# A change to a kernel

A Trainium2 kernel in raw Bass. Each change is traced through the code before it is run; then its result is given, and at the end why.

## The inputs

From the reference program:

~~~python
kernel_name = 'mk_prb_d1_jaxref_r4_24a59b'
_drawn_inputs = setup_inputs
def setup_inputs(seed: int=0):
    np.random.seed(seed)
    _w = jnp.asarray
    def _L0_attn_setup():
        import jax, jax.numpy as jnp
        import numpy as np
        H = 16
        key = jax.random.key(seed)
        ks = jax.random.split(key, 7)
        B, L, D, d = (1, 256, 256, 256 // H)
        s = 0.02
        return {'x': jax.random.normal(ks[0], (B, L, D), jnp.float32), 'Wq': jax.random.normal(ks[1], (D, D), jnp.float32) * s, 'Wk': jax.random.normal(ks[2], (D, D), jnp.float32) * s, 'Wv': jax.random.normal(ks[3], (D, D), jnp.float32) * s, 'Wo': jax.random.normal(ks[4], (D, D), jnp.float32) * s, 'gw': jax.random.normal(ks[5], (1, d), jnp.float32) * s, 'sw': jax.random.normal(ks[6], (1, d), jnp.float32) * s}
    _L0_attn_in = _L0_attn_setup()
    def _L0_ffn_setup():
        import jax, jax.numpy as jnp
        import numpy as np
        def _bitlinear(x, w_latent):
            scale = jax.lax.stop_gradient(jnp.clip(jnp.mean(jnp.abs(w_latent), axis=1, keepdims=True), 1e-05, None))
            tern = jnp.clip(jnp.round(w_latent / scale), -1.0, 1.0)
            w = w_latent + jax.lax.stop_gradient(tern - w_latent)
            return x @ (w * scale).T
        key = jax.random.key(seed)
        ks = jax.random.split(key, 6)
        dim, hidden, rank = (256, 1024, 16)
        B, S = (4, 1024)
        x = jax.random.normal(ks[0], (B, S, dim), dtype=jnp.float32)
        w_fc = 0.02 * jax.random.normal(ks[1], (hidden, dim), dtype=jnp.float32)
        w_proj = 0.02 * jax.random.normal(ks[2], (dim, hidden), dtype=jnp.float32)
        u = 0.02 * jax.random.normal(ks[3], (hidden, rank), dtype=jnp.float32)
        v = 0.02 * jax.random.normal(ks[4], (rank, dim), dtype=jnp.float32)
        fast_b = jax.random.normal(ks[5], (rank, rank), dtype=jnp.float32)
        gate = jnp.float32(0.05)
        return {'x': x, 'fast_b': fast_b, 'w_fc': w_fc, 'w_proj': w_proj, 'u': u, 'v': v, 'gate': gate}
    _L0_ffn_in = _L0_ffn_setup()
    _d = {'L0_attn_x': _L0_attn_in['x'], 'L0_attn_Wq': _L0_attn_in['Wq'], 'L0_attn_Wk': _L0_attn_in['Wk'], 'L0_attn_Wv': _L0_attn_in['Wv'], 'L0_attn_Wo': _L0_attn_in['Wo'], 'L0_attn_gw': _L0_attn_in['gw'], 'L0_attn_sw': _L0_attn_in['sw'], 'L0_ffn_fast_b': _L0_ffn_in['fast_b'], 'L0_ffn_w_fc': _L0_ffn_in['w_fc'], 'L0_ffn_w_proj': _L0_ffn_in['w_proj'], 'L0_ffn_u': _L0_ffn_in['u'], 'L0_ffn_v': _L0_ffn_in['v'], 'L0_ffn_gate': _L0_ffn_in['gate']}
    _x0 = _d['L0_attn_x']
    _d['L0_attn_x'] = jax.random.normal(jax.random.fold_in(jax.random.key(seed), 1), (8, 1024, 256), dtype=_x0.dtype)
    del _x0
    return _d
def setup_inputs(seed=0):
    import zlib
    import numpy as np
    out = dict(_drawn_inputs(seed))
    spreads = {}
    factors = {'L0_attn_Wq': 4.262,
     'L0_attn_Wk': 4.38,
     'L0_attn_Wv': 4.216,
     'L0_attn_Wo': 4.226,
     'L0_attn_gw': 8.0,
     'L0_attn_sw': 4.544,
     'L0_ffn_fast_b': 8.0,
     'L0_ffn_u': 8.0,
     'L0_ffn_v': 8.0,
     'L0_ffn_w_fc': 8.0}
    for name, (base, spread) in spreads.items():
        noise = np.random.default_rng([zlib.crc32(name.encode()), seed]).standard_normal(out[name].shape)
        drawn = base * np.exp(spread * noise) if base else spread * noise
        out[name] = jnp.asarray(drawn.astype(out[name].dtype))
    for name, factor in factors.items():
        out[name] = (out[name] * factor).astype(out[name].dtype)
    return out
~~~

## The kernel

This version passes the check below. Parts that the changes do not touch are left out, as marked.

~~~python
from contextlib import ExitStack
import numpy as np
import concourse.bass as bass
from concourse import mybir
F32 = mybir.dt.float32
F32R = mybir.dt.float32r
F16 = mybir.dt.float16
I32 = mybir.dt.int32
ALU = mybir.AluOpType
ACT = mybir.ActivationFunctionType
AX = mybir.AxisListType
P = 128
B, L, D = 8, 1024, 256
H, HD = 16, 16
HID = 1024
RANK = 16
KT = D // P
HT = HID // P
UNIT = 256
# ... lines 20 to 26 stand in the diff
FILLS = 12
FRONT_A = (XT, VG0, VG1, CUM, QS0, QS1)
def unit_after(b, u, k):
    return b + (u + k) // NU, (u + k) % NU
def exists(b):
    return not isinstance(b, int) or 0 <= b < B
def upto(b, u, per_unit, k):
# ... lines 34 to 40 stand in the diff
        def sb(name, shape, dt=F32):
            return ctx.enter_context(nc.sbuf_tensor(name, shape, dt))
        def psum(name):
            return ctx.enter_context(nc.psum_tensor(name, [P, 512], F32))
        def sem(name):
            return ctx.enter_context(nc.semaphore(name))
        shapes_sb = sb("shapes_sb", [P, 3 * P + KT * H])
        ident_sb = shapes_sb[:, 0:P]
        causal_sb = shapes_sb[:, P:2 * P]
        same_head_sb = shapes_sb[:, 2 * P:3 * P]
        head_of_sb = shapes_sb[:, 3 * P:].rearrange("p (t h) -> p t h", t=KT)
        ident16 = sb("ident16", [P, P], F16)
        ones = sb("ones", [P, P])
        w_stage = sb("w_stage", [P, KT, WTOK])
        wtok_h = sb("wtok_h", [P, KT, WTOK], F32R)
        wtok_l = sb("wtok_l", [P, KT, WTOK], F32R)
# ... lines 57 to 64 stand in the diff
        row_max = sb("row_max", [P, 2, KT])
# ... lines 66 to 80 stand in the diff
        x_sb = sb("x_sb", [P, NU, CH, D])
        stats = sb("stats", [P, CH, 6])
# ... lines 83 to 86 left out
        guess = sb("guess", [P, 2, CH])
        newton = sb("newton", [P, 2, CH, 2])
# ... lines 89 to 94 stand in the diff
        parts = sb("parts", [P, CH, 2 * H, 4, HD], F16)
        k_stack = sb("k_stack", [P, 2, CH, PAIRS, P], F16)
        q_diag = sb("q_diag", [P, 2, CH, PAIRS, 2, P], F16)
        q_t = sb("q_t", [P, 2, CH, KT, P])
        exp_neg = sb("exp_neg", [P, CH, 2 * H])
# ... lines 100 to 102 left out
        before = sb("before", [P, 2, CH, H])
# ... lines 104 to 106 left out
        write_rec = sb("write_rec", [P, CH, H])
        write = sb("write", [P, 2, CH, H])
# ... lines 109 to 119 left out
        relu, sq = relu_sq[:, 0:2], relu_sq[:, 2:4]
        sq_h = sb("sq_h", [P, 4, 512], F32R)
        sq_l = sb("sq_l", [P, 4, 512], F32R)
        y_both = sb("y_both", [P, 4, CH, D])
        y_scaled, y_out = y_both[:, 0:2], y_both[:, 2:4]
        fc_nat = relu_sq[:].rearrange("p g n -> p (g n)").rearrange("p (t n) -> p t n", t=HT)
        pj_nat = masked[:].rearrange("p g n -> p (g n)").rearrange("p (t n) -> p t n", t=KT)
        qk_nat = y_both[:, 0:2]
        fc_below = k_stack[:, 1].rearrange("p c g n -> p (c g n)").rearrange("p (t n) -> p t n", t=HT)
# ... lines 129 to 141 stand in the diff
        fc_loaded = sem("fc_loaded")
        proj_loaded = sem("proj_loaded")
        wo_loaded = sem("wo_loaded")
        zeroed = sem("zeroed")
# ... lines 146 to 156 stand in the diff
        log_var_done = sem("log_var_done")
        guess_done = sem("guess_done")
# ... lines 159 to 161 left out
        front_full = sem("front_full")
# ... lines 163 to 165 left out
        vg_done = sem("vg_done")
# ... lines 167 to 172 left out
        exp_neg_done = sem("exp_neg_done")
# ... lines 174 to 176 left out
        log_c_done = sem("log_c_done")
        decay_done = sem("decay_done")
        write_step = sem("write_step")
        write_done = sem("write_done")
# ... lines 181 to 195 left out
        sq_done = sem("sq_done")
        sq_h_done = sem("sq_h_done")
        sq_l_done = sem("sq_l_done")
        proj_done = sem("proj_done")
        y_full = sem("y_full")
# ... lines 201 to 213 stand in the diff
            flat = v_pad[:, par, c].rearrange("p h x -> p (h x)")[:, first * 2 * HD:(first + count) * 2 * HD]
            return flat.rearrange("p (g s e) -> p g s e", s=4, e=HD)[:, :, 0:4:3, :]
        block = ctx.enter_context(nc.Block())
        @block.sync
        def _(sp):
            def load(b, u):
                if not exists(b):
                    return
                if started(upto(b, u, 1, 0) - NU):
                    sp.wait_ge(y_out_done, upto(b, u, 1, 0) - NU)
                sp.dma_start(x_sb[:, u], x_v[b * NU + u]).then_inc(x_loaded[u], 16)
            def store(b, u):
                if not exists(b):
                    return
                sp.wait_ge(y_out_done, upto(b, u, 1, 0))
                sp.dma_start(out_v[b * NU + u], y_out[:, u % 2]).then_inc(stored[u % 2], 16)
            def slot(b, u):
                load(*unit_after(b, u, 3))
# ... lines 232 to 238 stand in the diff
            load(0, 2)
            for u in range(NU):
# ... lines 241 to 250 left out
        def _(pool):
            def waits_to_normalise(b, u):
# ... lines 253 to 255 left out
                if started(upto(b, u, FILLS, XT) - 2 * FILLS):
                    pool.wait_ge(front_full, upto(b, u, FILLS, XT) - 2 * FILLS)
            def normalise(b, u):
                if not exists(b):
                    return
# ... lines 261 to 266 stand in the diff
                par = u % 2
                pool.wait_ge(write_done, upto(b, u, 1, 0))
                pool.wait_ge(vg_done, upto(b, u, CH, CH - 1))
# ... lines 270 to 291 left out
            def attn_parts(b, u, c):
# ... lines 293 to 301 left out
                nc.gpsimd.tensor_tensor(attn_l[:, u % 2, c], attn[:, c], attn_h[:, u % 2, c].bitcast(F32),
                                        ALU.subtract).then_inc(attn_l_done, 1)
                if (u, c) == (NU - 1, CH - 1):
                    nc.gpsimd.memset(state_diag[:], 0.0).then_inc(state_diag_done, 1)
            def residual(b, u):
# ... lines 307 to 310 left out
                if exists(pb):
                    pool.wait_ge(stored[u % 2], (pb * (NU // 2) + pu // 2 + 1) * 16)
# ... lines 313 to 318 stand in the diff
                values_and_decay(*nxt)
# ... lines 320 to 323 left out
            def below(nat, tiles, scales, low):
                for t in range(tiles):
                    last = nc.gpsimd.tensor_scalar(low[:, t], nat[:, t], scales[:, 2, t:t + 1], None, ALU.is_lt)
# ... lines 327 to 332 stand in the diff
            nc.gpsimd.memset(q_diag[:], 0.0).then_inc(zeroed, 1)
            pool.wait_ge(setup_v, V_FC_SCALES)
# ... lines 335 to 341 stand in the diff
            with pool.Fori(1, B - 1) as b:
                for u in range(NU):
# ... lines 344 to 348 left out
        def _(act):
            def filled(b, u, fill):
                act.wait_ge(front_full, upto(b, u, FILLS, fill))
                return front_a if fill in FRONT_A else front_b
# ... lines 353 to 369 left out
            def projected(b, u, c):
# ... lines 371 to 380 left out
                if exists(pb):
                    act.wait_ge(front_full, upto(pb, pu, FILLS, QS1))
                nc.scalar.activation(parts[:, c, :, 0, :], bank[:].rearrange("p (h e) -> p h e", e=HD),
                                     ACT.Copy).then_inc(part_h_done, 1)
                bank = filled(b, u, [VG0, VG1][c])
                nc.scalar.activation(vg[:, par, c], bank[:, 0:VG], ACT.Copy).then_inc(vg_done, 1)
            def gate_exp(b, u):
                if not exists(b):
                    return
                act.wait_ge(vg_done, upto(b, u, CH, CH - 1))
# ... lines 391 to 397 stand in the diff
                act.wait_ge(dens_done, upto(b, u, 2, 1))
                pb, pu = unit_after(b, u, -1)
                if exists(pb):
                    act.wait_ge(front_full, upto(pb, pu, FILLS, CUM))
                    act.wait_ge(before_step, upto(pb, pu, 2, 1))
                nc.scalar.activation(log_den[:], gate_den[:], ACT.Ln).then_inc(log_den_done, 1)
            def keys_stacked(b, u, c):
                if not exists(b):
                    return
                bank = filled(b, u, [KS0, KS1][c])
# ... lines 408 to 410 left out
                nc.scalar.activation(k_stack[:, u % 2, c], bank[:].bitcast(F16).rearrange("p (g n) -> p g n", g=PAIRS),
                                     ACT.Copy).then_inc(k_stack_done, 1)
            def queries_stacked(b, u, c):
                if not exists(b):
# ... lines 415 to 426 stand in the diff
                bank = filled(b, u, QT)
                nc.scalar.activation(q_t[:, u % 2], bank[:].rearrange("p (c t n) -> p c t n", c=CH, t=KT),
                                     ACT.Copy).then_inc(q_t_done, 1)
# ... lines 430 to 437 left out
            def decay_transposed(b, u):
                if not exists(b):
                    return
                bank = filled(b, u, GCT)
# ... lines 442 to 444 left out
                nc.scalar.activation(decay_t[:, u % 2], bank[:].rearrange("p (c t n) -> p c t n", c=CH, t=KT),
                                     ACT.Copy).then_inc(decay_t_done, 1)
            def squares(b, u, q):
# ... lines 448 to 451 left out
                nc.scalar.activation(relu[:, n], hid_bank[n][:], ACT.Relu).then_inc(relu_done, 1)
# ... lines 453 to 459 stand in the diff
                squares(*prev, 0)
                projected(*nxt, 1)
# ... lines 462 to 464 left out
                queries_stacked(*nxt, 0)
                squares(*prev, 1)
# ... lines 467 to 472 stand in the diff
                queries_stacked(*nxt, 1)
                decay_transposed(*nxt)
                xt_high(*after)
            def abs_sums(nat, tiles, scales, scratch):
# ... lines 477 to 499 stand in the diff
                act.wait_ge(fc_loaded, 16)
                abs_sums(fc_nat, HT, fc_scale, fc_abs)
                act.wait_ge(proj_loaded, 16)
                act.wait_ge(abs_sums_done, 1)
# ... lines 504 to 521 stand in the diff
                keys_stacked(*first, 1)
                proj_taken(1)
                queries_stacked(*first, 1)
                decay_transposed(*first)
# ... lines 526 to 528 left out
            act.dma_start(qk_nat, w_qk.rearrange("w (t p) n -> p w t n", p=P)).then_inc(heads_loaded, 16)
            act.dma_start(gates_sb[:], gates.rearrange("g p t -> p g t")).then_inc(heads_loaded, 16)
            act.dma_start(fc_nat, w_fc.rearrange("(t p) n -> p t n", p=P)).then_inc(fc_loaded, 16)
            act.dma_start(pj_nat, w_proj.rearrange("(t p) n -> p t n", p=P)).then_inc(proj_loaded, 16)
# ... lines 533 to 543 left out
        def _(dve):
            steps = [0]
            def count(ins):
                steps[0] += 1
                ins.then_inc(setup_v, 1)
            def step(ins):
                count(ins)
                dve.wait_ge(setup_v, steps[0])
            def head_scales():
# ... lines 553 to 556 left out
                dve.wait_ge(setup_pe, PE_HEAD_SUM)
# ... lines 558 to 563 left out
                nc.vector.tensor_scalar(sw_diag[:, 0], head_of_sb[:, 0], sw_col[:, 0:1], None, ALU.mult)
                count(nc.vector.tensor_scalar(sw_diag[:, 1], head_of_sb[:, 1], sw_col[:, 1:2], None, ALU.mult))
# ... lines 566 to 575 stand in the diff
                count(nc.vector.tensor_tensor(cols, cols, hid_bank[0][:].unsqueeze(1).to_broadcast([P, KT, 2 * D]),
# ... lines 577 to 585 stand in the diff
                count(nc.vector.tensor_scalar(scales[:, 2], scales[:, 0], -0.5, None, ALU.mult))
            def ternary(nat, tiles, scales, low):
                for t in range(tiles):
# ... lines 589 to 599 stand in the diff
                step(nc.vector.reciprocal(inv_proj[:], proj_scale[:]))
# ... lines 601 to 606 left out
            def set_up():
                first, second = (0, 0), (0, 1)
                nc.vector.memset(before[:], 0.0)
                stats_of(*first)
                waits_for_stats(*first)
# ... lines 612 to 614 left out
                dve.wait_ge(heads_loaded, 16 * 3)
                nc.vector.tensor_copy(ident16[:], ident_sb)
                head_scales()
# ... lines 618 to 623 stand in the diff
                assert steps[0] == V_PJ_SCALES
                xt_low(*first)
# ... lines 626 to 638 left out
                assert steps[0] == V_PJ_TERNARY
                stats_of(*second)
# ... lines 641 to 652 stand in the diff
                xt_low(*second)
                dve.wait_ge(ffn_fill, FFN_FILLS)
            def stats_of(b, u):
# ... lines 656 to 658 left out
                for c in range(CH):
                    last = nc.vector.bn_stats(stats[:, c], x_sb[:, u, c])
                last.then_inc(stats_done, 1)
# ... lines 662 to 723 left out
            def sums_before(b, u):
# ... lines 725 to 732 left out
                if u == NU - 1:
                    nc.vector.memset(before[:, 1 - par, 0], 0.0).then_inc(before_step, 1)
# ... lines 735 to 737 left out
            def clip_log(b, u):
                if not exists(b):
                    return
                dve.wait_ge(front_full, upto(b, u, FILLS, CUM))
                pb, pu = unit_after(b, u, -1)
                if exists(pb):
# ... lines 744 to 749 stand in the diff
                par = u % 2
                dve.wait_ge(decay_done, upto(b, u, 1, 0))
                nc.vector.scalar_tensor_tensor(out=write_full[:], in0=decay[:], scalar=1e-6, in1=write_den[:],
                                               op0=ALU.add, op1=ALU.mult).then_inc(write_step, 1)
                dve.wait_ge(write_step, upto(b, u, 2, 0))
                nc.vector.reciprocal(write_rec[:], write_full[:]).then_inc(write_step, 1)
                pb, pu = unit_after(b, u, -2)
# ... lines 757 to 763 stand in the diff
                nc.vector.scalar_tensor_tensor(out=decay_out[:], in0=decay[:], scalar=1e-6,
                                               in1=unscale[:].unsqueeze(1).to_broadcast([P, CH, H]),
                                               op0=ALU.add, op1=ALU.mult).then_inc(decay_out_done, 1)
# ... lines 767 to 795 left out
            def split_squares(b, u, q):
                if not exists(b):
                    return
                n = q % 2
                dve.wait_ge(sq_done, upto(b, u, 4, q))
                if started(upto(b, u, 4, q) - 4):
                    dve.wait_ge(proj_done, upto(b, u, 4, q) - 4)
                nc.vector.tensor_copy(sq_h[:, q], sq[:, n]).then_inc(sq_h_done, 1)
                dve.wait_ge(sq_h_done, upto(b, u, 4, q))
                nc.vector.tensor_tensor(sq_l[:, q], sq[:, n], sq_h[:, q].bitcast(F32), ALU.subtract).then_inc(sq_l_done, 1)
# ... lines 806 to 815 left out
            def slot(b, u):
# ... lines 817 to 836 left out
                clip_log(*nxt)
# ... lines 838 to 845 stand in the diff
            for u in range(NU):
# ... lines 847 to 854 left out
        def _(pe):
            mm = nc.tensor.matmul
            def head_products():
                pe.wait_ge(heads_loaded, 16 * 3)
                pe.wait_ge(setup_v, V_ROW_MAX)
                mm(score_bank[0][:, 0:2 * KT], same_head_sb, row_max[:].rearrange("p w t -> p (w t)"),
                   start=True, stop=True).then_inc(setup_pe, 1)
                pe.wait_ge(setup_v, V_SW_DIAG)
# ... lines 863 to 869 left out
                for t in range(KT):
# ... lines 871 to 884 stand in the diff
                        last = nc.tensor.transpose(proj_banks[i][:, j * D + o * P:j * D + o * P + P],
                                                   pj_nat[:, o, (2 * i + j) * P:(2 * i + j) * P + P], ident_sb)
                last.then_inc(ffn_fill, 1)
            def proj_scale_row():
                for o in range(KT):
                    last = mm(y_bank[:, o * P:o * P + P], pj_scale[:, 0, o:o + 1].to_broadcast([P, P]), ident_sb,
                              start=True, stop=True)
                last.then_inc(ffn_fill, 1)
            def set_up():
                first, second = (0, 0), (0, 1)
                head_products()
                tokens_t(*first)
# ... lines 897 to 925 stand in the diff
                pb, pu = unit_after(b, u, -1)
                if exists(pb):
                    pe.wait_ge(q_diag_done, upto(pb, pu, 2 * CH, 3))
                for c in range(CH):
                    pe.wait_ge(xn_done, upto(b, u, CH, c))
                    for t in range(KT):
                        at = (c * KT + t) * P
                        last = nc.tensor.transpose(front_a[:, at:at + P], xn[:, u % 2, c, t * P:t * P + P], ident_sb)
                last.then_inc(front_full, 1)
# ... lines 935 to 956 left out
            def stack_keys(b, u, c):
# ... lines 958 to 965 left out
                for g in range(PAIRS):
                    last = nc.tensor.transpose(bank[:, g * P:g * P + P],
                                               parts[:, c, H + 2 * g:H + 2 * g + 2].rearrange("p h s e -> p (h s e)"),
                                               ident16[:])
                last.then_inc(front_full, 1)
            def stack_queries(b, u, c):
                if not exists(b):
                    return
                bank = front_a[:].bitcast(F16)
                if c == 0:
# ... lines 976 to 981 stand in the diff
                                               ident16[:])
                last.then_inc(front_full, 1)
            def queries_t(b, u):
# ... lines 985 to 987 left out
                for c in range(CH):
                    for t in range(KT):
                        at = (c * KT + t) * P
                        last = nc.tensor.transpose(front_b[:, at:at + P], qk[:, u % 2, c, t * P:t * P + P], ident_sb)
                last.then_inc(front_full, 1)
            def cumulate(b, u):
                if not exists(b):
                    return
                pe.wait_ge(q_diag_done, upto(b, u, 2 * CH, 1))
# ... lines 997 to 1004 stand in the diff
                pe.wait_ge(k_stack_done, upto(b, u, CH, 1))
                pe.wait_ge(decay_rep_done, upto(b, u, 1, 0))
                for c in range(CH):
                    for t in range(KT):
                        at = (c * KT + t) * P
                        last = nc.tensor.transpose(front_b[:, at:at + P], decay_rep[:, c, t * P:t * P + P], ident_sb)
                last.then_inc(front_full, 1)
            def scores(b, u, c, g):
                if not exists(b):
                    return
                par = u % 2
# ... lines 1016 to 1045 left out
            def carried(b, u, c):
# ... lines 1047 to 1051 left out
                for t in range(KT):
                    last = mm(attn_bank[:, t * P:t * P + P], state_diag[:, t], q_t[:, u % 2, c, t],
                              start=False, stop=True, skip_group_check=True)
                last.then_inc(attn_full, 1)
            def hidden(b, u, q):
                if not exists(b):
                    return
# ... lines 1059 to 1072 stand in the diff
                    return
                if q == 0:
# ... lines 1075 to 1078 left out
                for i in range(2):
                    for c in range(CH):
                        for n, part in enumerate((sq_h, sq_l)):
                            at = i * UNIT + c * P
                            last = mm(y_bank[:, c * D:(c + 1) * D], part[:, q, at:at + P], wproj_t[:, 2 * q + i],
# ... lines 1084 to 1096 left out
            def slot(b, u):
# ... lines 1098 to 1132 left out
                attn_projected(*prev)
            set_up()
# ... lines 1135 to 1141 stand in the diff
                    slot(b, u)
            for u in range(NU):
                slot(B - 1, u)
            slot(B, 0)
def kernel(**inputs):
    import concourse.bacc as _bacc
    from concourse.bass_utils import run_bass_kernel_spmd as _run
    a = {k: np.asarray(v) for k, v in inputs.items()}
    heads = np.arange(D) // HD
# ... lines 1151 to 1161 stand in the diff
                                 axis=1).astype(np.float32),
# ... lines 1163 to 1170 left out
~~~

## The check

Each version is built for the chip and then run in the instruction-level simulator with its race detector on. The run must end, and the outputs must be finite and agree with the reference within bounds. A version can fail by a data race, a semaphore race, a deadlock, NaN or inf, wrong values, a read of memory that it has not written, or a refusal by the build. The simulator fills memory that was never written with NaN and refuses most reads of bytes that still belong to an earlier tile.

## Change 1, to the kernel above

~~~diff
--- before.py
+++ after.py
@@ -20,7 +20,8 @@
 CH = UNIT // P
 NU = L // UNIT
 PAIRS = H // 2
-VG = D + 2 * H
+LOGITS = D + RANK
+VG = LOGITS + 2 * H
 WTOK = 2 * D + VG
 EPS = 1e-5
 (XT, QK0, VG0, QK1, VG1, KS0, QS0, CUM, QT, KS1, QS1, GCT) = range(12)
@@ -34,7 +35,7 @@
     return (b * NU + u) * per_unit + k + 1
 def started(value):
     return not isinstance(value, int) or value > 0
-def gated_attention_ternary_ffn(nc, x, w_qk, w_qkv_t, wo_t, gates, low_rank, w_fc, w_proj, shapes, out):
+def gated_attention_ternary_ffn(nc, x, w_qk, w_qkvz_t, wo_t, gates, low_rank, w_fc, w_proj, shapes, out):
     x_v = x.rearrange("b l d -> (b l) d").rearrange("(t c p) d -> t p c d", c=CH, p=P)
     out_v = out.rearrange("b l d -> (b l) d").rearrange("(t c p) d -> t p c d", c=CH, p=P)
     with ExitStack() as ctx:
@@ -57,8 +58,8 @@
         wo_stage = sb("wo_stage", [P, KT, D])
         wo_h = sb("wo_h", [P, KT, D], F32R)
         wo_l = sb("wo_l", [P, KT, D], F32R)
-        wfc_h = sb("wfc_h", [P, KT, HID], F32R)
-        wfc_l = sb("wfc_l", [P, KT, HID], F32R)
+        wfc_t = sb("wfc_t", [P, KT, HID], F32R)
+        rank_w = sb("rank_w", [P, HID], F32R)
         wproj_t = sb("wproj_t", [P, HT, D], F32R)
         proj_scale = sb("proj_scale", [P, D])
         unscale = sb("unscale", [P, H])
@@ -66,15 +67,14 @@
         head_pow = sb("head_pow", [P, 2, KT])
         head_inv = sb("head_inv", [P, 2, KT])
         head_un = sb("head_un", [P, KT])
-        gates_sb = sb("gates_sb", [P, 2, KT])
-        gw_col, sw_col = gates_sb[:, 0], gates_sb[:, 1]
+        gates_sb = sb("gates_sb", [P, 3, KT])
+        gw_col, sw_col, rank_gate = gates_sb[:, 0], gates_sb[:, 1], gates_sb[:, 2, 0:1]
         sw_diag = sb("sw_diag", [P, KT, H])
-        low_rank_sb = sb("low_rank_sb", [RANK, RANK + D + HID + 1])
-        fbt_sb = low_rank_sb[:, 0:RANK]
-        v_sb = low_rank_sb[:, RANK:RANK + D]
-        ut_sb = low_rank_sb[:, RANK + D:RANK + D + HID]
-        gate_sb = low_rank_sb[:, RANK + D + HID:]
-        fbv = sb("fbv", [RANK, D])
+        low_rank_sb = sb("low_rank_sb", [RANK, 3 * RANK + HID])
+        fb_sb = low_rank_sb[:, 0:3 * RANK]
+        ut_sb = low_rank_sb[:, 3 * RANK:]
+        fc_inv = sb("fc_inv", [P, HT])
+        rank_scale = sb("rank_scale", [P, HT])
         fc_scale = sb("fc_scale", [P, 3, HT])
         pj_scale = sb("pj_scale", [P, 3, KT])
         inv_proj = sb("inv_proj", [P, D])
@@ -89,6 +89,8 @@
         rstd = sb("rstd", [P, 2, CH])
         xn = sb("xn", [P, 2, CH, D])
         xt_h = sb("xt_h", [P, NU, CH, KT, P], F32R)
+        z3 = sb("z3", [P, CH, P])
+        z_stack = sb("z_stack", [P, NU, CH * P], F32R)
         xt_l = sb("xt_l", [P, NU, CH, KT, P], F32R)
         qk = sb("qk", [P, 2, CH, 2 * D])
         vg = sb("vg", [P, 2, CH, VG])
@@ -129,13 +131,16 @@
         spare = y_both[:, 2:4].rearrange("p g c n -> p (g c n)").bitcast(F16)
         fc_abs = spare.rearrange("p (t n) -> p t n", t=HT)
         pj_below = spare.rearrange("p (t n) -> p t n", t=KT)
-        fc_diag = qk[:, 1].rearrange("p c n -> p (c n)").rearrange("p (t n) -> p t n", t=HT)
+        rank_nat = y_both[:, 0:2].rearrange("p g c n -> p (g c n)").rearrange("p (t n) -> p t n", t=HT)
         front_a = psum("front_a")
         front_b = psum("front_b")
         score_bank = [psum("score_a"), psum("score_b")]
         attn_bank = psum("attn_bank")
         hid_bank = [psum("hid_a"), psum("hid_b")]
         y_bank = psum("y_bank")
+        z3_done = sem("z3_done")
+        z_h_done = sem("z_h_done")
+        z_l_done = sem("z_l_done")
         x_loaded = [sem(f"x_loaded{i}") for i in range(NU)]
         heads_loaded = sem("heads_loaded")
         tokens_w_loaded = sem("tokens_w_loaded")
@@ -146,11 +151,10 @@
         setup_v = sem("setup_v")
         setup_pe = sem("setup_pe")
         abs_sums_done = sem("abs_sums_done")
-        fc_diag_done = sem("fc_diag_done")
         below_done = sem("below_done")
         wtok_h_done = sem("wtok_h_done")
         ffn_fill = sem("ffn_fill")
-        ffn_h_done = sem("ffn_h_done")
+        ffn_taken = sem("ffn_taken")
         stats_done = sem("stats_done")
         moments_done = sem("moments_done")
         ln_ready = sem("ln_ready")
@@ -201,13 +205,13 @@
         y_scaled_done = sem("y_scaled_done")
         y_out_done = sem("y_out_done")
         stored = [sem("stored_even"), sem("stored_odd")]
-        V_ROW_MAX, V_HEAD_SCALES, V_SW_DIAG, V_FC_SCALES, V_W_STAGE, V_SMALL_READ, V_PJ_SCALES, V_WTOK, V_FC_TERNARY = (
-            1, 5, 6, 8, 9, 12, 14, 16, 17)
-        V_PJ_TERNARY, V_FC_LOW, V_DONE = 18, 22, 27
+        V_ROW_MAX, V_HEAD_SCALES, V_SW_DIAG, V_FC_SCALES, V_FC_INV, V_W_STAGE, V_RANK_NAT, V_PJ_SCALES = (
+            1, 5, 6, 8, 10, 11, 14, 16)
+        V_WTOK, V_FC_TERNARY, V_PJ_TERNARY, V_RANK_LOW, V_DONE = 18, 19, 20, 22, 27
         PE_HEAD_SUM, PE_SMALL = 1, 2
         fc_banks = [hid_bank[0], hid_bank[1], y_bank, attn_bank]
         proj_banks = [*score_bank, *hid_bank]
-        PROJ_FILL, SCALE_ROW_FILL, FFN_FILLS = (4, 5, 7, 8), 6, 9
+        FC_FILL, RANK_FILL, PROJ_FILL, SCALE_ROW_FILL, FFN_FILLS = (0, 3, 4, 5), (1, 2), (6, 7, 9, 10), 8, 11
         def heads_bc(ap, n):
             return ap.unsqueeze(len(ap.shape)).to_broadcast([*ap.shape, n])
         def v_heads(par, c, first, count):
@@ -232,7 +236,7 @@
                 store(*unit_after(b, u, -1))
             load(0, 0)
             sp.dma_start(shapes_sb[:], shapes).then_inc(heads_loaded, 16)
-            sp.dma_start(w_stage[:, :, 0:3 * D], w_qkv_t.rearrange("(t p) n -> p t n", p=P)).then_inc(tokens_w_loaded, 16)
+            sp.dma_start(w_stage[:, :, 0:2 * D + LOGITS], w_qkvz_t.rearrange("(t p) n -> p t n", p=P)).then_inc(tokens_w_loaded, 16)
             sp.dma_start(low_rank_sb[:], low_rank).then_inc(tokens_w_loaded, 16)
             sp.dma_start(wo_stage[:], wo_t.rearrange("(t p) n -> p t n", p=P)).then_inc(wo_loaded, 16)
             load(0, 1)
@@ -261,6 +265,16 @@
                 for c in range(CH):
                     nc.gpsimd.tensor_scalar(xn[:, u % 2, c], x_sb[:, u, c], neg_mean[:, u % 2, c:c + 1],
                                             rstd[:, u % 2, c:c + 1], ALU.add, ALU.mult).then_inc(xn_done, 1)
+            def repeat_z(b, u):
+                if not exists(b):
+                    return
+                pool.wait_ge(vg_done, upto(b, u, CH, CH - 1))
+                if started(upto(b, u, FILLS, CUM) - FILLS):
+                    pool.wait_ge(front_full, upto(b, u, FILLS, CUM) - FILLS)
+                nc.gpsimd.tensor_tensor(z3[:, :, 0:3 * RANK].rearrange("p c (s k) -> p c s k", s=3),
+                                        vg[:, u % 2, :, D:LOGITS].unsqueeze(2).to_broadcast([P, CH, 3, RANK]),
+                                        ones[:, 0:CH * 3 * RANK].rearrange("p (c s k) -> p c s k", c=CH, s=3),
+                                        ALU.mult).then_inc(z3_done, 1)
             def values_and_decay(b, u):
                 if not exists(b):
                     return
@@ -313,6 +327,7 @@
                 nc.gpsimd.tensor_tensor(y_out[:, u % 2], y_scaled[:, u % 2], x_sb[:, u], ALU.add).then_inc(y_out_done, 1)
             def slot(b, u):
                 nxt, prev, after = unit_after(b, u, 1), unit_after(b, u, -1), unit_after(b, u, 2)
+                repeat_z(*nxt)
                 diagonal_state(b, u, 0)
                 attn_parts(b, u, 0)
                 waits_to_normalise(*after)
@@ -327,6 +342,7 @@
                 last.then_inc(below_done, 1)
             nc.gpsimd.memset(state_diag[:], 0.0).then_inc(zeroed, 1)
             nc.gpsimd.memset(ones[:], 1.0).then_inc(zeroed, 1)
+            nc.gpsimd.memset(z3[:], 0.0).then_inc(zeroed, 1)
             waits_to_normalise(0, 0)
             normalise(0, 0)
             nc.gpsimd.memset(v_pad[:], 0.0).then_inc(zeroed, 1)
@@ -335,7 +351,7 @@
             below(fc_nat, HT, fc_scale, fc_below)
             pool.wait_ge(setup_v, V_PJ_SCALES)
             below(pj_nat, KT, pj_scale, pj_below)
-            pool.wait_ge(zeroed, 4)
+            pool.wait_ge(zeroed, 5)
             slot(-1, NU - 1)
             for u in range(NU):
                 slot(0, u)
@@ -391,7 +407,7 @@
                 pb, pu = unit_after(b, u, -1)
                 if exists(pb):
                     act.wait_ge(dens_done, upto(pb, pu, 2, 1))
-                nc.scalar.activation(exp_neg[:], vg[:, u % 2, :, D:VG], ACT.Exp, scale=-1.0).then_inc(exp_neg_done, 1)
+                nc.scalar.activation(exp_neg[:], vg[:, u % 2, :, LOGITS:VG], ACT.Exp, scale=-1.0).then_inc(exp_neg_done, 1)
             def gate_log(b, u):
                 if not exists(b):
                     return
@@ -415,12 +431,17 @@
                     return
                 bank = filled(b, u, [QS0, QS1][c])
                 if isinstance(b, int) and b == 0 and u < 2:
-                    act.wait_ge(zeroed, 4)
+                    act.wait_ge(zeroed, 5)
                 for half in range(2):
                     rows = slice(64 * half, 64 * half + 64)
                     nc.scalar.activation(q_diag[rows, u % 2, c, :, half, :],
                                          bank[rows].bitcast(F16).rearrange("p (g n) -> p g n", g=PAIRS),
                                          ACT.Copy).then_inc(q_diag_done, 1)
+            def z_high(b, u):
+                if not exists(b):
+                    return
+                bank = filled(b, u, CUM)
+                nc.scalar.activation(z_stack[:, u], bank[:, CH * H:CH * H + CH * P], ACT.Copy).then_inc(z_h_done, 1)
             def query_t(b, u):
                 if not exists(b):
                     return
@@ -453,7 +474,11 @@
                 if started(upto(b, u, 4, q) - 2):
                     act.wait_ge(sq_l_done, upto(b, u, 4, q) - 2)
                 act.wait_ge(relu_done, upto(b, u, 4, q))
-                nc.scalar.activation(sq[:, n], relu[:, n], ACT.Square).then_inc(sq_done, 1)
+                for i in range(2):
+                    half = slice(i * UNIT, (i + 1) * UNIT)
+                    last = nc.scalar.activation(sq[:, n, half], relu[:, n, half], ACT.Square,
+                                                scale=fc_scale[:, 0, 2 * q + i:2 * q + i + 1])
+                last.then_inc(sq_done, 1)
             def slot(b, u):
                 nxt, prev, after = unit_after(b, u, 1), unit_after(b, u, -1), unit_after(b, u, 2)
                 projected(*nxt, 0)
@@ -467,6 +492,7 @@
                 squares(*prev, 2)
                 rstd_guess(*after)
                 decay_exp(*nxt)
+                z_high(*nxt)
                 query_t(*nxt)
                 squares(*prev, 3)
                 keys_stacked(*nxt, 1)
@@ -477,23 +503,20 @@
                 for t in range(tiles):
                     last = nc.scalar.activation(scratch[:, t], nat[:, t], ACT.Abs, accum_out=scales[:, 0, t:t + 1])
                 last.then_inc(abs_sums_done, 1)
-            def fc_diagonals():
-                act.wait_ge(heads_loaded, 16 * 3)
-                act.wait_ge(setup_v, V_FC_SCALES)
-                for t in range(HT):
-                    last = nc.scalar.activation(fc_diag[:, t], ident_sb, ACT.Copy, scale=fc_scale[:, 0, t:t + 1])
-                last.then_inc(fc_diag_done, 1)
             def token_weights_high():
                 act.wait_ge(setup_v, V_W_STAGE)
                 nc.scalar.activation(wtok_h[:], w_stage[:], ACT.Copy).then_inc(wtok_h_done, 1)
-            def fc_high(i):
-                act.wait_ge(ffn_fill, i + 1)
-                nc.scalar.activation(wfc_h[:, i // 2, 512 * (i % 2):512 * (i % 2) + 512], fc_banks[i][:],
-                                     ACT.Copy).then_inc(ffn_h_done, 1)
+            def fc_taken(i):
+                act.wait_ge(ffn_fill, FC_FILL[i] + 1)
+                nc.scalar.activation(wfc_t[:, i // 2, 512 * (i % 2):512 * (i % 2) + 512], fc_banks[i][:],
+                                     ACT.Copy).then_inc(ffn_taken, 1)
+            def rank_high(i):
+                act.wait_ge(ffn_fill, RANK_FILL[i] + 1)
+                nc.scalar.activation(rank_w[:, 512 * i:512 * i + 512], score_bank[i][:], ACT.Copy).then_inc(ffn_taken, 1)
             def proj_taken(i):
                 act.wait_ge(ffn_fill, PROJ_FILL[i] + 1)
                 nc.scalar.activation(wproj_t[:, 2 * i:2 * i + 2, :], proj_banks[i][:].rearrange("p (t n) -> p t n", t=2),
-                                     ACT.Copy).then_inc(ffn_h_done, 1)
+                                     ACT.Copy).then_inc(ffn_taken, 1)
             def set_up():
                 first, second = (0, 0), (0, 1)
                 rstd_guess(*first)
@@ -504,18 +527,20 @@
                 abs_sums(pj_nat, KT, pj_scale, pj_below)
                 xt_high(*first)
                 token_weights_high()
-                fc_diagonals()
                 projected(*first, 0)
                 projected(*first, 1)
                 gate_exp(*first)
                 gate_log(*first)
-                fc_high(0)
+                fc_taken(0)
                 keys_stacked(*first, 0)
                 queries_stacked(*first, 0)
-                fc_high(1)
-                fc_high(2)
-                fc_high(3)
+                rank_high(0)
+                rank_high(1)
+                fc_taken(1)
+                fc_taken(2)
+                fc_taken(3)
                 rstd_guess(*second)
+                z_high(*first)
                 query_t(*first)
                 decay_exp(*first)
                 proj_taken(0)
@@ -566,10 +591,10 @@
                 assert steps[0] == V_SW_DIAG
             def token_weights():
                 for t in range(KT):
-                    nc.vector.tensor_scalar(w_stage[:, t, 3 * D:3 * D + H], head_of_sb[:, t], gw_col[:, t:t + 1], None,
+                    nc.vector.tensor_scalar(w_stage[:, t, 2 * D + LOGITS:2 * D + LOGITS + H], head_of_sb[:, t], gw_col[:, t:t + 1], None,
                                             ALU.mult)
                 dve.wait_ge(setup_pe, PE_SMALL)
-                nc.vector.tensor_copy(w_stage[:, :, 3 * D + H:WTOK],
+                nc.vector.tensor_copy(w_stage[:, :, 2 * D + LOGITS + H:WTOK],
                                       hid_bank[1][:, 0:KT * H].rearrange("p (t h) -> p t h", t=KT))
                 dve.wait_ge(tokens_w_loaded, 16 * 2)
                 cols = w_stage[:, :, 0:2 * D]
@@ -577,9 +602,11 @@
                                               ALU.mult))
                 assert steps[0] == V_W_STAGE
                 count(nc.vector.tensor_scalar(unscale[:], score_bank[1][:, 0:H], 1.0 / HD, None, ALU.mult))
-                count(nc.vector.tensor_copy(fbv[:], score_bank[0][0:RANK, 0:D]))
-                count(nc.vector.tensor_scalar(ut_sb, ut_sb, gate_sb[:, 0:1], None, ALU.mult))
-                assert steps[0] == V_SMALL_READ
+                step(nc.vector.memset(rank_nat, 0.0))
+                count(nc.vector.tensor_tensor(rank_nat[:, :, 0:3 * RANK],
+                                              score_bank[0][:, 0:HT * 3 * RANK].rearrange("p (t k) -> p t k", t=HT),
+                                              heads_bc(rank_scale[:], 3 * RANK), ALU.mult))
+                assert steps[0] == V_RANK_NAT
             def scales_of(scales, width):
                 step(nc.vector.tensor_scalar(scales[:, 0], scales[:, 0], 1.0 / width, 1e-5, ALU.mult, ALU.max))
                 nc.vector.tensor_scalar(scales[:, 1], scales[:, 0], 0.5, None, ALU.mult)
@@ -589,11 +616,11 @@
                     last = nc.vector.scalar_tensor_tensor(out=nat[:, t], in0=nat[:, t], scalar=scales[:, 1, t:t + 1],
                                                           in1=low[:, t], op0=ALU.is_gt, op1=ALU.subtract)
                 count(last)
-            def fc_low(i):
-                cols = wfc_h[:, i // 2, 512 * (i % 2):512 * (i % 2) + 512]
-                dve.wait_ge(ffn_h_done, i + 1)
-                count(nc.vector.tensor_tensor(wfc_l[:, i // 2, 512 * (i % 2):512 * (i % 2) + 512], fc_banks[i][:],
-                                              cols.bitcast(F32), ALU.subtract))
+            def rank_low(i):
+                rows, cols = slice(2 * RANK, 3 * RANK), slice(512 * i, 512 * i + 512)
+                dve.wait_ge(ffn_taken, RANK_FILL[i] + 1)
+                count(nc.vector.tensor_tensor(rank_w[rows, cols], score_bank[i][rows], rank_w[rows, cols].bitcast(F32),
+                                              ALU.subtract))
             def output_weights():
                 dve.wait_ge(ffn_fill, SCALE_ROW_FILL + 1)
                 step(nc.vector.tensor_copy(proj_scale[:], y_bank[:, 0:D]))
@@ -618,6 +645,9 @@
                 dve.wait_ge(abs_sums_done, 1)
                 scales_of(fc_scale, D)
                 assert steps[0] == V_FC_SCALES
+                step(nc.vector.reciprocal(fc_inv[:], fc_scale[:, 0]))
+                count(nc.vector.tensor_scalar(rank_scale[:], fc_inv[:], rank_gate, None, ALU.mult))
+                assert steps[0] == V_FC_INV
                 token_weights()
                 dve.wait_ge(abs_sums_done, 2)
                 scales_of(pj_scale, HID)
@@ -641,12 +671,11 @@
                 waits_for_stats(*second)
                 moments_of(*second)
                 scalars_of(*second)
-                fc_low(0)
-                fc_low(1)
-                fc_low(2)
-                fc_low(3)
+                rank_low(0)
+                rank_low(1)
+                assert steps[0] == V_RANK_LOW
                 clip_log(*first)
-                assert steps[0] == V_FC_LOW
+                z_low(*first)
                 refine_rstd(*second)
                 decays(*first)
                 output_weights()
@@ -744,6 +773,12 @@
                     dve.wait_ge(decay_done, upto(pb, pu, 1, 0))
                 nc.vector.tensor_scalar(log_c[:], front_a[:, 0:CH * H].rearrange("p (c h) -> p c h", c=CH), 30.0, -30.0,
                                         ALU.min, ALU.max).then_inc(log_c_done, 1)
+            def z_low(b, u):
+                if not exists(b):
+                    return
+                dve.wait_ge(z_h_done, upto(b, u, 1, 0))
+                nc.vector.tensor_tensor(z_stack[0:RANK, u], front_a[0:RANK, CH * H:CH * H + CH * P],
+                                        z_stack[0:RANK, u].bitcast(F32), ALU.subtract).then_inc(z_l_done, 1)
             def decays(b, u):
                 if not exists(b):
                     return
@@ -757,7 +792,7 @@
                 if exists(pb):
                     dve.wait_ge(v_pad_done, upto(pb, pu, CH, CH - 1))
                 dve.wait_ge(write_step, upto(b, u, 2, 1))
-                nc.vector.tensor_tensor(write[:, par], write_rec[:], vg[:, par, :, D + H:VG], ALU.mult).then_inc(write_done, 1)
+                nc.vector.tensor_tensor(write[:, par], write_rec[:], vg[:, par, :, LOGITS + H:VG], ALU.mult).then_inc(write_done, 1)
                 pb, pu = unit_after(b, u, -1)
                 if exists(pb):
                     dve.wait_ge(decay_rep_done, upto(pb, pu, 1, 0))
@@ -838,8 +873,9 @@
                 split_squares(*prev, 2)
                 refine_rstd(*after)
                 decays(*nxt)
+                z_low(*nxt)
+                split_squares(*prev, 3)
                 chunk_out(b, u, 1)
-                split_squares(*prev, 3)
                 xt_low(*after)
                 scale_y(*prev)
             set_up()
@@ -871,14 +907,19 @@
                     mm(score_bank[1][:, 0:H], head_un[:, t:t + 1].to_broadcast([P, P]), head_of_sb[:, t],
                        start=(t == 0), stop=(t == KT - 1))
                 pe.wait_ge(tokens_w_loaded, 16 * 2)
-                mm(score_bank[0][0:RANK, 0:D], fbt_sb, v_sb, start=True, stop=True).then_inc(setup_pe, 1)
+                for j in range(HT):
+                    last = mm(score_bank[0][:, j * 3 * RANK:(j + 1) * 3 * RANK], ut_sb[:, j * P:j * P + P], fb_sb,
+                              start=True, stop=True)
+                last.then_inc(setup_pe, 1)
             def fc_weights(i):
-                t, g = i // 2, i % 2
                 for j in range(4):
-                    mm(fc_banks[i][:, j * P:j * P + P], fc_nat[:, 4 * g + j, t * P:t * P + P], fc_diag[:, 4 * g + j],
-                       start=(j == 0), stop=False, skip_group_check=True)
-                mm(fc_banks[i][:], fbv[:, t * P:t * P + P], ut_sb[:, 512 * g:512 * g + 512],
-                   start=False, stop=True, skip_group_check=True).then_inc(ffn_fill, 1)
+                    last = nc.tensor.transpose(fc_banks[i][:, j * P:j * P + P],
+                                               fc_nat[:, 4 * (i % 2) + j, (i // 2) * P:(i // 2 + 1) * P], ident_sb)
+                last.then_inc(ffn_fill, 1)
+            def rank_weights(i):
+                for j in range(4):
+                    last = nc.tensor.transpose(score_bank[i][:, j * P:j * P + P], rank_nat[:, 4 * i + j], ident_sb)
+                last.then_inc(ffn_fill, 1)
             def proj_weights(i):
                 for j in range(2):
                     for o in range(KT):
@@ -897,29 +938,29 @@
                 pe.wait_ge(setup_v, V_WTOK)
                 project(*first, 0)
                 project(*first, 1)
-                pe.wait_ge(fc_diag_done, 1)
                 pe.wait_ge(setup_v, V_FC_TERNARY)
                 fc_weights(0)
                 stack_keys(*first, 0)
                 stack_queries(*first, 0)
+                rank_weights(0)
+                rank_weights(1)
                 fc_weights(1)
                 fc_weights(2)
                 fc_weights(3)
                 cumulate(*first)
                 queries_t(*first)
-                pe.wait_ge(setup_v, V_PJ_TERNARY)
+                pe.wait_ge(setup_v, V_RANK_LOW)
                 proj_weights(0)
                 stack_keys(*first, 1)
                 proj_weights(1)
-                pe.wait_ge(setup_v, V_FC_LOW - 1)
+                pe.wait_ge(ffn_taken, FC_FILL[2] + 1)
                 proj_scale_row()
                 stack_queries(*first, 1)
                 decay_rows(*first)
                 tokens_t(*second)
                 proj_weights(2)
                 proj_weights(3)
-                pe.wait_ge(ffn_h_done, 6)
-                pe.wait_ge(setup_v, V_FC_LOW)
+                pe.wait_ge(ffn_taken, PROJ_FILL[1] + 1)
             def tokens_t(b, u):
                 if not exists(b):
                     return
@@ -976,6 +1017,7 @@
                     pe.wait_ge(vg_done, upto(b, u, CH, 1))
                 else:
                     pe.wait_ge(log_c_done, upto(b, u, 1, 0))
+                    pe.wait_ge(z_l_done, upto(b, u, 1, 0))
                 for g in range(PAIRS):
                     last = nc.tensor.transpose(bank[:, g * P:g * P + P],
                                                parts[:, c, 2 * g:2 * g + 2].rearrange("p h s e -> p (h s e)"),
@@ -997,8 +1039,11 @@
                 pe.wait_ge(before_step, upto(b, u, 2, 0))
                 cum = front_a[:, 0:CH * H]
                 mm(cum, causal_sb, log_den[:].rearrange("p c h -> p (c h)"), start=True, stop=False)
-                mm(cum, ones[:], before[:, u % 2].rearrange("p c h -> p (c h)"),
-                   start=False, stop=True).then_inc(front_full, 1)
+                mm(cum, ones[:], before[:, u % 2].rearrange("p c h -> p (c h)"), start=False, stop=True)
+                pe.wait_ge(z3_done, upto(b, u, 1, 0))
+                for c in range(CH):
+                    last = nc.tensor.transpose(front_a[:, CH * H + c * P:CH * H + c * P + P], z3[:, c], ident_sb)
+                last.then_inc(front_full, 1)
             def decay_rows(b, u):
                 if not exists(b):
                     return
@@ -1059,14 +1104,15 @@
                 bank = hid_bank[q % 2]
                 if started(upto(b, u, 4, q) - 2):
                     pe.wait_ge(relu_done, upto(b, u, 4, q) - 2)
+                pe.wait_ge(z_l_done, upto(b, u, 1, 0))
                 for i in range(2):
                     j = 2 * q + i
-                    n = 0
+                    place = bank[:, i * UNIT:(i + 1) * UNIT]
                     for t in range(KT):
-                        for lhs, rhs in ((wfc_h, xt_h), (wfc_h, xt_l), (wfc_l, xt_h)):
-                            last = mm(bank[:, i * UNIT:(i + 1) * UNIT], lhs[:, t, j * P:j * P + P], rhs[:, u, :, t],
-                                      start=(n == 0), stop=(n == 3 * KT - 1))
-                            n += 1
+                        for part in (xt_h, xt_l):
+                            mm(place, wfc_t[:, t, j * P:j * P + P], part[:, u, :, t],
+                               start=(t == 0 and part is xt_h), stop=False)
+                    last = mm(place, rank_w[:, j * P:j * P + P], z_stack[:, u], start=False, stop=True)
                 last.then_inc(hid_full, 1)
             def projected(b, u, q):
                 if not exists(b):
@@ -1135,7 +1181,7 @@
             for u in range(NU):
                 if u == 1:
                     pe.wait_ge(setup_v, V_DONE)
-                    pe.wait_ge(ffn_h_done, 8)
+                    pe.wait_ge(ffn_taken, FFN_FILLS - 1)
                 slot(0, u)
             with pe.Fori(1, B - 1) as b:
                 for u in range(NU):
@@ -1151,11 +1197,11 @@
     arrays = {
         "x": a["L0_attn_x"],
         "w_qk": np.stack([a["L0_attn_Wq"], a["L0_attn_Wk"]]),
-        "w_qkv_t": np.concatenate([a[f"L0_attn_W{w}"].T for w in "qkv"], axis=1),
+        "w_qkvz_t": np.concatenate([*(a[f"L0_attn_W{w}"].T for w in "qkv"), a["L0_ffn_v"].T], axis=1),
         "wo_t": a["L0_attn_Wo"].T,
-        "gates": np.stack([np.tile(a[f"L0_attn_{w}w"].reshape(HD), H).reshape(KT, P).T for w in "gs"]),
-        "low_rank": np.concatenate([a["L0_ffn_fast_b"].T, a["L0_ffn_v"], a["L0_ffn_u"].T,
-                                    np.broadcast_to(a["L0_ffn_gate"].reshape(1, 1), (RANK, 1))], axis=1),
+        "gates": np.stack([*(np.tile(a[f"L0_attn_{w}w"].reshape(HD), H).reshape(KT, P).T for w in "gs"),
+                           np.broadcast_to(a["L0_ffn_gate"].reshape(1, 1), (P, KT))]),
+        "low_rank": np.concatenate([*[a["L0_ffn_fast_b"]] * 3, a["L0_ffn_u"].T], axis=1),
         "w_fc": a["L0_ffn_w_fc"], "w_proj": a["L0_ffn_w_proj"],
         "shapes": np.concatenate([np.eye(P), np.triu(np.ones((P, P))), heads[:P, None] == heads[None, :P],
                                   (heads[:, None] == np.arange(H)).reshape(KT, P, H).transpose(1, 0, 2).reshape(P, KT * H)],
~~~

### Trace

1. Hunks in order.
- Constants: LOGITS = 272, VG = 304, WTOK = 816.
- `w_qkvz_t` replaces `w_qkv_t`.
- `wfc_t` and `rank_w` replace `wfc_h` and `wfc_l`.
- `gates_sb` gets 3 rows, `low_rank_sb` is [16, 48+1024], `fc_inv` and `rank_scale` are new.
- New `z3` [P,2,128] and `z_stack` [P,4,256] F32R.
- `rank_nat` aliases `y_both[:, 0:2]`; semaphores `z3_done`, `z_h_done`, `z_l_done` are new; `fc_diag_done` goes; `ffn_h_done` becomes `ffn_taken`.
- V_* and *_FILL constants renumbered.
- SP: wider `w_stage` load.
- Pool: `repeat_z`, memset of `z3`, `zeroed` wait 5.
- ACT: LOGITS offsets, `z_high`, scaled Square, `fc_taken`, `rank_high`; `fc_diagonals` removed.
- DVE: `rank_nat` build, `rank_low`, `fc_inv`, `z_low`, `split_squares(prev, 3)` before `chunk_out`.
- PE: eight rank matmuls, transposes in `fc_weights`, `rank_weights` and `cumulate`, new `hidden`, new waits.
- Host arrays.

2. `setup_v` count. V_FC_SCALES 8, reciprocal 9, `rank_scale` 10, `cols` 11, `unscale` 12, memset 13, `rank_nat` 14, proj scales 16, then +2 shifts to 18, 19, 20, `rank_low` 21, 22. Before, 22 to V_DONE was 5 steps; it is again 22 to 27. The asserts agree.

3. Fill count. PE order: fc0 (0), rank0 (1), rank1 (2), fc1..3 (3, 4, 5), proj0, proj1 (6, 7), scale row (8), proj2, proj3 (9, 10): 11 fills, matching the constants. ACT's `ffn_taken`: fc0 = 1, rank 2, 3, fc 4, 5, 6, proj 7 to 10. `rank_low(i)` waits 2, 3: after `rank_high(i)`. `FC_FILL[2] + 1` = 5 is `fc_taken(2)`, the read of `y_bank`, before `proj_scale_row` overwrites it. `PROJ_FILL[1] + 1` = 8 covers fc3 on `attn_bank` and proj1. `FFN_FILLS - 1` = 10 is the last take. `proj_weights(2)`, `(3)` overwrite the hid banks, read at takes 1 and 4, and PE has already waited for 5.

4. `score_bank` reuse. `rank_weights` follows `wait_ge(setup_v, V_FC_TERNARY)` = 19, past the DVE reads at 12 and 14 and the write of `rank_nat` at 14. `proj_weights(0)` waits for 22, which follows `rank_low`, itself behind `rank_high`. Does the rank matmul over columns 0:384 hit the `row_max` result in `score_bank[0][:, 0:4]`? PE waited V_SW_DIAG = 6, after the head scales at 5. The eight `start=True` groups share one bank but none accumulates, so clearing bits loses no data.

5. `rank_nat` alias with `qk_nat`. PE's readers of `qk_nat` sit in `head_products` (lines left out) before the PE_SMALL increment; DVE waits `setup_pe, PE_SMALL` before the memset. The memset is a `step`, so it completes before the product. Closed by those two waits.

6. Same-engine reads on DVE in set-up. `fc_inv` reads `fc_scale[:, 0]`, written by a `step`; `rank_scale` reads `fc_inv`, also a `step`. `rank_gate` arrives under `heads_loaded, 16 * 3`. Now `rank_scale` itself: it is written by `count(nc.vector.tensor_scalar(rank_scale[:], ...))`, increment 10, with no wait. It is read in `token_weights` by the product at 14. Between them, `step(nc.vector.memset(rank_nat, 0.0))` waits `setup_v >= 13`. All increments come from DVE, and 13 needs every one of the 13 issued so far, so 10 is included.

7. `zeroed`. Pool memsets: `state_diag`, `ones`, `z3`, `v_pad`, `q_diag` = 5. `pool.wait_ge(zeroed, 5)` precedes `slot(-1, NU - 1)`, whose `repeat_z(0, 0)` reads `ones` and writes `z3`. Columns 48:128 of `z3` stay zero.

8. `repeat_z`. It waits `vg_done` for chunk 1 of the unit and `front_full` at the previous CUM. For (0,0) the second value is 8 − 12 < 0, skipped; for (0,1) it is 20 − 12 = 8, the CUM whose increment now rides on the last `z3` transpose. Deadlock at (0,0)? `vg_done` 2 comes from ACT `projected(first, 1)`, which needs only earlier PE fills. The last unit (7,3) is called from slot (7,2), count 32.

9. Who next overwrites `vg[:, par]`? ACT `projected` of unit n+2. Its VG fill on PE comes after CUM of unit n, which waited `z3_done` n. ACT waits on that fill through `filled`, so the Pool read is ordered before the overwrite.

10. `front_a` at CUM. Columns 0:32 hold the sums, 32:288 the two transposes, within 512. PE waited `q_diag_done` for QS0's readers first. The transposes follow the closed group and change bits only. Readers afterwards: DVE `clip_log` reads `front_a[:, 0:CH * H]`, ACT `z_high` reads `bank[:, 32:288]`, DVE `z_low` reads rows 0:16 of 32:288.

11. Are `clip_log` and `z_high` ordered? In the slot ACT runs `decay_exp(*nxt)` and then `z_high(*nxt)`. `decay_exp` is left out. `clip_log` waits for the previous `decay_done` before writing `log_c`, which marks `decay_exp` as the consumer of `log_c` behind `log_c_done`; the slot order then looks closed. Set-up is different: ACT runs `rstd_guess(*second)`, `z_high(*first)`, `query_t`, and only then `decay_exp(*first)`. `z_high(first)` waits only `front_full >= 8`. DVE `clip_log(first)` waits the same value 8 and has no previous unit. DVE order: `scalars_of(second)`, `rank_low(0)`, `rank_low(1)`, `clip_log(first)`. `rstd_guess(second)` can at most order ACT after DVE work before `rank_low`. So both engines are released by the same increment and read the same bank, all 128 partitions, with nothing between them. The Trainium skill, "PSUM — Partial Sum Buffer", states that any two engines on one bank and quadrant collide, a ScalarE read with a VectorE read included, even on disjoint columns. This pair did not exist before the change.

12. `z_low` waits `z_h_done`, so it follows the ACT read; `stack_queries` with c = 1 waits `log_c_done` and `z_l_done` before overwriting the bank. While `z_low` reads `front_a`, ACT's `query_t` reads `front_b`.

13. `z_stack[:, u]` reuse: rewritten four units later, behind a CUM fill that PE issues after `hidden` of the older unit. `hidden` waits `z_l_done`.

14. Values. z rows: 0:16 low, 16:48 high. `rank_w` rows: 0:32 high, 32:48 low. The sum is z_lo·w_hi + z_hi·w_hi + z_hi·w_lo; rows 48:128 are zero on both sides. `rank_low` starts at partition 32, a quadrant start. `ut.T @ fast_b` times gate over scale, applied to v·x, reproduces u·fast_b·v. Square of scale·relu equals the old value, as scale > 0. Ternary values are exact. Moving `split_squares(prev, 3)` earlier needs `sq_done` from ACT, which comes after `z_high` and `query_t`; the waits of `chunk_out` are left out.

15. Space per partition: +4 KiB `rank_w`, −8 KiB `wfc_l`, +5 KiB z buffers, small others. Growth is about 1 KiB; the total cannot be formed.

16. Weighing. Counts, aliases and values hold. The one open fault is step 11: unordered ACT and DVE reads of bank `front_a` for unit (0,0), unordered on every schedule. It is read against read on disjoint columns, so a pass remains if the detector counts only overlapping writes. The forecast is a PSUM bank conflict reported as a data race.

Verdict before the run: it fails with a data race (chance of passing: 40 in 100).

### Result

The version failed with a data race.

~~~text
PsumBankConflict: PSUM bank conflict (core 0): Activation READ(front_a) and the earlier DVE READ(front_a) both use PSUM bank 0, partitions 0-31, and nothing orders them: the earlier instruction is DVE instruction #67 and engine Activation is only synchronized with DVE instructions through #64.
Prior Instruction I-1945 : DVE TensorScalarPtr wait:S[front_full]>=8 out=[dt.float32@log_c_set:[[32, 128], [1, 32]]] in=[dt.float32@front_a_set:[[512, 128], [1, 32]], 30, -30] op0=AluOpType.min reverse0=False op1=AluOpType.max reverse1=False apply_transpose=False is_tensor_scalar_addr=False is_scalar_tensor_tensor=False is_tensor_tensor_scan=False negate_second_output=False  update:S[log_c_done]++1
Current Instruction I-735 : ACT Activation wait:S[front_full]>=8 out=[dt.float32r@z_stack_set:[[1024, 128], [1, 256]]] in=[dt.float32@front_a_set+32:[[512, 128], [1, 256]], 0, 1, 0] func=ActivationFunctionType.Copy  update:S[z_h_done]++1
~~~

## Trying a fix

Step 11 found it: I-1945 is `clip_log`'s read for unit (0,0), I-735 is `z_high`'s, both released by `front_full` 8, while Activation is ordered only through DVE #64, before #67. `z_high` needs a wait on `log_c_done`, placed there to hold in every schedule.

~~~diff
--- before.py
+++ after.py
@@ -442,4 +442,5 @@
                     return
                 bank = filled(b, u, CUM)
+                act.wait_ge(log_c_done, upto(b, u, 1, 0))
                 nc.scalar.activation(z_stack[:, u], bank[:, CH * H:CH * H + CH * P], ACT.Copy).then_inc(z_h_done, 1)
             def query_t(b, u):
~~~

`log_c_done` rises when `clip_log` completes, so the ACT read follows the DVE read, and `z_low` already follows through `z_h_done`. No cycle appears in set-up: before `clip_log`, DVE needs only takes and fills that precede `z_high`. In slots the wait is likely covered by `decay_exp`. No count or space changes. The remaining risk is a second fault hidden by the first, such as the moved `split_squares` or the space total. Chance of passing: 83 in 100.

The patched version passed the check.

The run confirms that ordering ACT behind `clip_log` removes the report; it was not run on a chip. The patch cures the fault and gives up the set-up overlap of the two reads. A wait before `z_high(*first)` in `set_up` would be another place only if the left-out `decay_exp` orders the two readers in the slots. "DVE needs only takes and fills" is false: DVE also waits on `abs_sums_done`, `setup_pe` and loads. That `decay_exp` covers slots is a guess at left-out lines.

## Why change 1 failed

The rule is in the Trainium skill, "PSUM — Partial Sum Buffer": two engines on one bank and quadrant collide, read against read and disjoint columns included.

Before the change, the CUM fill had no concurrent ACT reader. The later `queries_stacked` read came behind a fill gated by `pe.wait_ge(log_c_done, ...)`.

On a chip the overlap, if the reads coincide, raises `PSUM_COLLISION` and the readers mostly get wrong data (not run).

The trace in hindsight. Step 11 decided it and holds. Step 15 was false, though it did not bear on the verdict: it left out the removed `fbv` (1024 bytes per partition) and the smaller `low_rank_sb` (900 bytes less). With those and the small additions to `vg`, the token weights, `gates_sb`, `fc_inv` and `rank_scale`, the printed shapes give a net change of -188 bytes, not a growth of about 1 KiB. Step 11's claims about `decay_exp` and `rstd_guess` rested on left-out lines. The message's "through #64" supports the one about `rstd_guess`; the patched version waits on `log_c_done` itself, so its pass does not show that `decay_exp` does. Steps 5, 14 and 15 also leaned on unprinted lines. The doubt in step 16, whether a read against a read on disjoint columns is reported, is settled: it is.

To carry over. When a change adds an access to a PSUM bank by a second engine, check that waits, directly or through a chain, order it against the other engine's accesses to the same bank and quadrant, reads and disjoint columns included. Check a hand-written `set_up` separately from `slot`, since its call order can differ.
